# A change to a kernel

A Trainium2 kernel in Tile for eight cores. Each change is traced through the code before it is run; then its result is given, and at the end why.

## The inputs

From the reference program:

~~~python
kernel_name = 'mk_seq_postln_d1_jaxref_r4_f0de2a'
~~~

The reference program's inputs, by name, type and shape, before any split over the cores:

~~~text
L0_attn_x: bfloat16 [4, 1024, 256]
L0_attn_time_decay: bfloat16 [256]
L0_attn_time_mix_k: bfloat16 [256]
L0_attn_time_mix_v: bfloat16 [256]
L0_attn_time_mix_r: bfloat16 [256]
L0_attn_time_mix_g: bfloat16 [256]
L0_attn_W_r: bfloat16 [256, 256]
L0_attn_W_k: bfloat16 [256, 256]
L0_attn_W_v: bfloat16 [256, 256]
L0_attn_W_g: bfloat16 [256, 256]
L0_attn_W_o: bfloat16 [256, 256]
L0_attn_ln_gamma: bfloat16 [256]
L0_attn_ln_beta: bfloat16 [256]
L0_ffn_w_gate: bfloat16 [704, 256]
L0_ffn_w_up: bfloat16 [704, 256]
L0_ffn_w_down: bfloat16 [256, 704]
~~~

## The kernel

This version passes the check below. Lines that stand in the diff are not repeated here, as marked.

~~~python
# ... lines 1 to 4 stand in the diff
F32 = mybir.dt.float32
BF = mybir.dt.bfloat16
I16 = mybir.dt.int16
I32 = mybir.dt.int32
OP = mybir.AluOpType
ACT = mybir.ActivationFunctionType
AX = mybir.AxisListType
def input_shard_spec():
    allm = ("core_a", "core_b", "hbm")
    return {
        "L0_attn_x": (("core_a", "core_b"), None, None),
        "L0_ffn_w_gate": (allm, None),
        "L0_ffn_w_up": (allm, None),
        "L0_ffn_w_down": (allm, None),
    }
# ... lines 20 to 181 stand in the diff
            t = psum(BF)
# ... lines 183 to 219 stand in the diff
                in1=Dk[:], op=OP.mult)
# ... lines 221 to 280 stand in the diff
            s64 = wp.tile([128, nb], F32, name=name + "s")
            nc.vector.tensor_scalar(out=s64[:], in0=am[:], scalar1=64.0 / 6.0, scalar2=64e-12, op0=OP.mult, op1=OP.max)
# ... lines 283 to 289 stand in the diff
            nc.vector.tensor_scalar(out=M[:].bitcast(I16), in0=xs[:].bitcast(I16), scalar1=0x7F80, scalar2=0x0040, op0=OP.bitwise_and, op1=OP.bitwise_or)
            nc.vector.tensor_scalar(out=M[:], in0=M[:], scalar1=64.0, scalar2=1.5, op0=OP.mult, op1=OP.max)
            nc.vector.tensor_tensor(out=xs[:], in0=M[:], in1=xs[:], op=OP.add)
            nc.vector.tensor_tensor(out=xs[:], in0=xs[:], in1=M[:], op=OP.subtract)
            q = wp.tile([128, 16, nb], BF, name=name + "q")
            nc.vector.tensor_tensor(out=q[:], in0=xs[:], in1=sb[:].unsqueeze(1).broadcast_to([128, 16, nb]), op=OP.mult)
            return q
        nhalf = cp.tile([128, 1], F32, name="nhalf")
        nc.vector.memset(nhalf[:], -0.5)
        def stats(src, name):
            st = wp.tile([128, 6], F32, name=name + "st")
# ... lines 301 to 369 stand in the diff
            hv = hh[:].rearrange("p e b -> p b e")
            for nh in range(2):
                pg, pu = psum(), psum()
                for gu, t in ((0, pg), (1, pu)):
                    for ch in range(2):
                        k = (gu * 2 + ch) * 88
                        nc.tensor.matmul(t[:, 0:352], xqT[:, ch, :], wg[:, nh * 4:nh * 4 + 4, k:k + 88], start=(ch == 0), stop=(ch == 1))
                sg = wp.tile([128, 352], BF, name="sg")
# ... lines 378 to 402 stand in the diff
                inc = cc.remote_dma_broadcast_einops(og[:], ob[:], remote_sem=recv, repeat="R p f -> S p R f")
# ... lines 404 to 406 stand in the diff
~~~

## The check

Each version is built for the chip and then run in the instruction-level simulator with its race detector on. The run must end, and the outputs must be finite and agree with the reference within bounds. A version can fail by a data race, a semaphore race, a deadlock, NaN or inf, wrong values, a read of memory that it has not written, or a refusal by the build. The simulator fills memory that was never written with NaN and refuses most reads of bytes that still belong to an earlier tile. Tile gives a tile its slot at its first write; tiles of one tag take their slots in the order in which the code first writes them, while other ready work may be reordered; a deadlock over slots is found when the kernel is built. The race detector takes semaphore waits and drains, with what follows from them, as order. Queue order serves between TensorE's matmuls and transposes, except in the row-tile case below; on another engine it does not order a compute instruction's write after an earlier compute instruction's read, whatever the distance. It also counts as data races, when nothing orders them, two engines on one PSUM bank and 32-partition quadrant, reads included; two matmuls from different row tiles of one tiling mode into one bank and quadrant; and two Pool instructions in which different Q7 cores both read or both write the same 16 partitions, the cores being counted from each operand's start partition. A wait on an engine's compute instruction covers its earlier compute instructions. Most reads of SBUF or PSUM bytes last written under another tensor's name are refused, padding included.

## Change 1, to the kernel above

~~~diff
--- before.py
+++ after.py
@@ -1,4 +1,5 @@
 import numpy as np
+import ml_dtypes
 import concourse.bass as bass
 import concourse.tile as tile
 from concourse import mybir
@@ -20,162 +21,102 @@
 def _consts():
     p = np.arange(128)
     s = p % 64
-    cols = []
     ca = [16 * a + 7.5 for a in range(4)]
-    cols += [np.where(s // 16 <= a, -(ca[a] - s), 0.0) for a in range(4)]
+    cols = [np.where(s // 16 <= a, -(ca[a] - s), 0.0) for a in range(4)]
     cols += [np.where(s // 16 <= a, 0.0, -1.0e4) for a in range(4)]
-    cols += [np.where(s // 16 == a, -(s - ca[a]), 0.0) for a in range(4)]
-    cols += [np.where(s // 16 == a, 0.0, -1.0e4) for a in range(4)]
-    cols += [-(s + 8.5)]
     cols += [-(503.5 - (128 * m + p)) for m in range(4)]
-    cols += [(p // 16 == h) * 1.0 for h in range(8)]
+    cols += [(s // 16 == j) * 1.0 for j in range(4)]
     cols += [((p % 32) // 16 == c // 16) * 1.0 for c in range(32)]
-    cols += [(t >= s) * 1.0 for t in range(64)]
-    return np.ascontiguousarray(np.stack(cols, 1).astype(np.float32))
+    cols += [np.full(128, t - (16 * (t // 16) + 7.5)) for t in range(64)]
+    cols += [np.full(128, t + 8.5) for t in range(64)]
+    f = np.ascontiguousarray(np.stack(cols, 1).astype(np.float32))
+    eye = np.eye(128)
+    b = [eye] + [eye * (s // 16 == a)[:, None] for a in range(4)]
+    b += [(np.arange(64)[None, :] >= s[:, None]) * 1.0]
+    return f, np.ascontiguousarray(np.concatenate(b, 1).astype(ml_dtypes.bfloat16))
 def kernel(tc, ins, outs):
     nc = tc.nc
     x = ins["L0_attn_x"]
     out = outs[0]
-    cst_d = nc.inline_tensor(_consts(), name="cst_tab")
-    flag_np = np.zeros((2, 128), np.float32)
-    flag_np[0, :] = -1.0e5
+    cf, cb = _consts()
+    cst_d = nc.inline_tensor(cf, name="cst_tab")
+    cstb_d = nc.inline_tensor(cb, name="cstb_tab")
+    flag_np = np.zeros((2, 128, 3), np.float32)
+    flag_np[0, :] = [-1.0e5, 1.0, 0.0]
+    flag_np[1, :] = [0.0, 0.0, 1.0]
     flag_d = nc.inline_tensor(flag_np, name="flag_tab")
-    idn_d = nc.inline_tensor(np.eye(128, dtype=np.float32), name="idn_tab")
-    NCST = 29 + 32 + 64
+    NF, NBT = cf.shape[1], cb.shape[1]
     pid = nc.sync.partition_id()
     half = pid % 2
     with (
         tc.tile_pool(name="cst", bufs=1) as cp,
-        tc.tile_pool(name="wk", bufs=2) as wp,
+        tc.tile_pool(name="wk", bufs=3) as wp,
         tc.tile_pool(name="ps", bufs=8, space=bass.MemoryType.PSUM) as pp,
         nc.allow_low_precision("bf16 matmul operands"),
     ):
         def psum(dt=F32, name="ps"):
             return pp.tile([128, 512 if dt == F32 else 1024], dt, tag="ps", name=name)
-        xo = cp.tile([128, 4, 256], BF, name="xo")
-        nc.sync.dma_start(out=xo[:], in_=x[0, bass.ds(half * 512, 512), :].rearrange("(m p) c -> p m c", p=128))
-        xpf = cp.tile([128, 4, 256], BF, name="xpf")
-        nc.scalar.dma_start(out=xpf[:], in_=x[0, 0:512, :].rearrange("(m p) c -> p m c", p=128))
-        wsrc = ["L0_attn_W_k", "L0_attn_W_v", "L0_attn_W_r", "L0_attn_W_g", "L0_attn_W_o"]
-        wn = cp.tile([128, 5, 2, 256], BF, name="wn")
-        for i, n in enumerate(wsrc):
-            eng = [nc.scalar, nc.sync][i % 2]
-            eng.dma_start(out=wn[:, i, :, :], in_=ins[n][:, :].rearrange("(o p) c -> p o c", p=128))
-        idf = cp.tile([128, 128], F32, name="idf")
-        nc.gpsimd.dma_start(out=idf[:], in_=idn_d[:])
-        cst = cp.tile([128, NCST], F32, name="cst")
-        nc.gpsimd.dma_start(out=cst[:], in_=cst_d[:])
-        wt = cp.tile([128, 3, 176], BF, name="wt")
-        for i, n in enumerate(["L0_ffn_w_gate", "L0_ffn_w_up", "L0_ffn_w_down"]):
-            nc.gpsimd.dma_start(out=wt[:, i, :], in_=ins[n][:, :].flatten().rearrange("(p f) -> p f", p=128))
-        mixc = cp.tile([128, 4, 2], BF, name="mixc")
-        with nc.allow_non_contiguous_dma("small vectors"):
-            for i, n in enumerate(["k", "v", "r", "g"]):
-                nc.gpsimd.dma_start(out=mixc[:, i, :], in_=ins["L0_attn_time_mix_" + n][:].rearrange("(h p) -> p h", p=128))
-            xprev = cp.tile([128, 2, 2], BF, name="xprev")
-            nc.sync.dma_start(out=xprev[:, 0, :], in_=x[0, bass.ds(half * 510 + 1, 1), :].rearrange("o (h p) -> p (o h)", p=128))
-            nc.sync.dma_start(out=xprev[:, 1, :], in_=x[0, 1:2, :].rearrange("o (h p) -> p (o h)", p=128))
-            flag = cp.tile([128, 1], F32, name="flag")
-            nc.sync.dma_start(out=flag[:], in_=flag_d[bass.ds(half, 1), :].rearrange("o p -> p o"))
         td = ins["L0_attn_time_decay"]
         eb = cp.tile([128, 256], BF, name="eb")
         nc.scalar.dma_start(out=eb[:], in_=td[:].unsqueeze(0).broadcast_to([128, 256]))
-        tdp = cp.tile([128, 2, 32], BF, name="tdp")
-        for q in range(4):
-            src = td[:].rearrange("(h q c) -> q h c", h=2, q=4)[q].unsqueeze(0).broadcast_to([32, 2, 32])
-            nc.scalar.dma_start(out=tdp[32 * q:32 * q + 32, :, :], in_=src)
+        cstb = cp.tile([128, NBT], BF, name="cstb")
+        nc.scalar.dma_start(out=cstb[:], in_=cstb_d[:])
+        wn = cp.tile([128, 5, 2, 256], BF, name="wn")
+        def wload(eng, i, n):
+            eng.dma_start(out=wn[:, i, :, :], in_=ins["L0_attn_W_" + n][:, :].rearrange("(o p) c -> p o c", p=128))
+        wload(nc.scalar, 0, "k")
+        xpf = cp.tile([128, 4, 256], BF, name="xpf")
+        nc.sync.dma_start(out=xpf[:], in_=x[0, 0:512, :].rearrange("(m p) c -> p m c", p=128))
+        wload(nc.sync, 1, "v")
+        xo = cp.tile([128, 4, 256], BF, name="xo")
+        nc.sync.dma_start(out=xo[:], in_=x[0, bass.ds(half * 512, 512), :].rearrange("(m p) c -> p m c", p=128))
+        flag = cp.tile([128, 3], F32, name="flag")
+        nc.sync.dma_start(out=flag[:], in_=flag_d[bass.ds(half, 1), :, :].rearrange("o p k -> (o p) k"))
+        wload(nc.sync, 2, "r")
+        wload(nc.sync, 3, "g")
+        wload(nc.sync, 4, "o")
+        cst = cp.tile([128, NF], F32, name="cst")
+        nc.gpsimd.dma_start(out=cst[:], in_=cst_d[:])
+        mixc = cp.tile([128, 5, 2], BF, name="mixc")
+        with nc.allow_non_contiguous_dma("small vectors"):
+            for i, n in enumerate(["mix_k", "mix_v", "mix_r", "mix_g", "decay"]):
+                nc.gpsimd.dma_start(out=mixc[:, i, :], in_=ins["L0_attn_time_" + n][:].rearrange("(h p) -> p h", p=128))
+        wt = cp.tile([128, 688], BF, name="wt")
+        nc.gpsimd.dma_start(out=wt[0:88, 0:256], in_=ins["L0_ffn_w_gate"][:, :])
+        nc.gpsimd.dma_start(out=wt[0:88, 256:512], in_=ins["L0_ffn_w_up"][:, :])
+        nc.gpsimd.dma_start(out=wt[:, 512:688], in_=ins["L0_ffn_w_down"][:, :].rearrange("r (q f) -> (r q) f", q=4))
         gam = cp.tile([128, 256], BF, name="gam")
-        nc.scalar.dma_start(out=gam[:], in_=ins["L0_attn_ln_gamma"][:].unsqueeze(0).broadcast_to([128, 256]))
+        nc.gpsimd.dma_start(out=gam[:], in_=ins["L0_attn_ln_gamma"][:].unsqueeze(0).broadcast_to([128, 256]))
         bet = cp.tile([128, 256], BF, name="bet")
-        nc.scalar.dma_start(out=bet[:], in_=ins["L0_attn_ln_beta"][:].unsqueeze(0).broadcast_to([128, 256]))
-        idb = cp.tile([128, 128], BF, name="idb")
-        nc.vector.tensor_copy(idb[:], idf[:])
-        cmask = cp.tile([128, 64], BF, name="cmask")
-        nc.vector.tensor_copy(cmask[:], cst[:, 61:125])
-        mixf = cp.tile([128, 4, 2], F32, name="mixf")
-        nc.vector.tensor_copy(mixf[:], mixc[:])
+        nc.gpsimd.dma_start(out=bet[:], in_=ins["L0_attn_ln_beta"][:].unsqueeze(0).broadcast_to([128, 256]))
+        idb = cstb[:, 0:128]
+        cmask = cstb[:, 640:704]
+        warm = cp.tile([128, 1], F32, name="warm")
+        nc.vector.memset(warm[:], 0.0)
+        warm2 = cp.tile([128, 1], F32, name="warm2")
+        nc.scalar.activation(out=warm2[:], in_=warm[:], func=ACT.Exp)
+        Sx = cp.tile([128, 2, 8, 4, 32], BF, name="Sx")
+        nc.vector.memset(Sx[:], 0.0)
+        scd = cp.tile([128, 64, 8], F32, name="scd")
+        nc.vector.memset(scd[:], 0.0)
+        mixf = cp.tile([128, 2, 4, 2], F32, name="mixf")
+        nc.vector.tensor_copy(mixf[:, 1], mixc[:, 0:4])
+        nc.vector.tensor_scalar(out=mixf[:, 0], in0=mixc[:, 0:4], scalar1=-1.0, scalar2=1.0, op0=OP.mult, op1=OP.add)
         ee = cp.tile([128, 256], F32, name="ee")
         nc.scalar.activation(out=ee[:], in_=eb[:], func=ACT.Exp)
         nc.vector.tensor_scalar(out=ee[:], in0=ee[:], scalar1=10.0, scalar2=None, op0=OP.min)
-        eep = cp.tile([128, 2, 32], F32, name="eep")
-        nc.scalar.activation(out=eep[:], in_=tdp[:], func=ACT.Exp)
-        nc.vector.tensor_scalar(out=eep[:], in0=eep[:], scalar1=10.0, scalar2=None, op0=OP.min)
         Dk = cp.tile([128, 2, 4, 128], BF, name="Dk")
-        Dp = cp.tile([128, 2, 5, 128], BF, name="Dp")
-        Dx = cp.tile([128, 4, 256], BF, name="Dx")
         ee2 = ee[:].rearrange("p (h c) -> p h c", h=2)
         for a in range(4):
             nc.scalar.activation(out=Dk[:, :, a, :], in_=ee2, func=ACT.Exp, scale=cst[:, a:a + 1], bias=cst[:, 4 + a:5 + a])
-        for m in range(4):
-            nc.scalar.activation(out=Dx[:, m, :], in_=ee[:], func=ACT.Exp, scale=cst[:, 17 + m:18 + m], bias=flag[:])
-        for a in range(4):
-            nc.scalar.activation(out=Dp[:, :, a, :], in_=ee2, func=ACT.Exp, scale=cst[:, 8 + a:9 + a], bias=cst[:, 12 + a:13 + a])
-        nc.scalar.activation(out=Dp[:, :, 4, :], in_=ee2, func=ACT.Exp, scale=cst[:, 16:17])
-        scd = cp.tile([128, 64, 8], F32, name="scd")
-        nc.vector.memset(scd[:], 0.0)
-        for b in range(1, 8):
-            nc.scalar.activation(out=scd[:, :, b], in_=eep[:].rearrange("p h c -> p (h c)"), func=ACT.Exp, scale=-64.0)
-        NB = 33
-        wtb = wt[:].rearrange("p i (b e) -> p (i b) e", e=16)
-        wam = cp.tile([128, NB], F32, name="wam")
-        nc.vector.tensor_reduce(out=wam[:], in_=wtb, axis=AX.X, op=OP.max, apply_absolute_value=True)
-        wsc = cp.tile([128, NB], F32, name="wsc")
-        nc.vector.tensor_scalar(out=wsc[:], in0=wam[:], scalar1=1.0 / 6.0, scalar2=1e-12, op0=OP.mult, op1=OP.max)
-        wri = cp.tile([128, NB], F32, name="wri")
-        nc.vector.reciprocal(out=wri[:], in_=wsc[:])
-        nc.vector.tensor_scalar(out=wri[:], in0=wri[:], scalar1=float(1.0 - 2.0 ** -22), scalar2=None, op0=OP.mult)
-        wxn = cp.tile([128, NB, 16], F32, name="wxn")
-        nc.vector.tensor_tensor(out=wxn[:], in0=wtb, in1=wri[:].unsqueeze(2).broadcast_to([128, NB, 16]), op=OP.mult)
-        wM = cp.tile([128, NB, 16], F32, name="wM")
-        wMi = wM[:].bitcast(I32)
-        nc.vector.tensor_scalar(out=wMi, in0=wxn[:].bitcast(I32), scalar1=0x7F800000, scalar2=0x00400000, op0=OP.bitwise_and, op1=OP.bitwise_or)
-        nc.vector.tensor_scalar(out=wM[:], in0=wM[:], scalar1=1.5, scalar2=None, op0=OP.max)
-        C22 = float(2.0 ** 22)
-        nc.vector.scalar_tensor_tensor(out=wxn[:], in0=wM[:], scalar=C22, in1=wxn[:], op0=OP.mult, op1=OP.add)
-        nc.vector.scalar_tensor_tensor(out=wxn[:], in0=wM[:], scalar=-C22, in1=wxn[:], op0=OP.mult, op1=OP.add)
-        wq = cp.tile([128, 3, 176], BF, name="wq")
-        nc.vector.tensor_tensor(out=wq[:].rearrange("p i (b e) -> p (i b) e", e=16), in0=wxn[:],
-                                in1=wsc[:].unsqueeze(2).broadcast_to([128, NB, 16]), op=OP.mult)
-        wscr = nc.dram_tensor("wscr", [3, 128 * 176], BF, kind="Internal")
-        nc.sync.dma_start(out=wscr[:, :].rearrange("i (p f) -> p i f", p=128), in_=wq[:])
-        wr = cp.tile([88, 2, 256], BF, name="wr")
-        nc.sync.dma_start(out=wr[:], in_=wscr[0:2, :].rearrange("i (r c) -> r i c", r=88))
-        wd = cp.tile([32, 704], BF, name="wd")
-        nc.sync.dma_start(out=wd[:], in_=wscr[2, :].rearrange("(r c) -> r c", r=32))
-        ws = cp.tile([128, 544], BF, name="ws")
-        tp = psum(BF)
-        wrp = cp.tile([88, 2, 256], BF, name="wrp")
-        for gu in range(2):
-            nc.vector.tensor_copy(wrp[:, gu, :].rearrange("r (e b) -> r e b", e=16), wr[:, gu, :].rearrange("r (b e) -> r e b", e=16))
-            for ch in range(2):
-                k = gu * 2 + ch
-                nc.tensor.transpose(tp[:, k * 88:k * 88 + 88], wrp[:, gu, ch * 128:ch * 128 + 128], idb[0:88, 0:88])
-        nc.scalar.copy(out=ws[:, 0:352], in_=tp[:, 0:352])
-        tp2 = psum(BF)
-        wdp = cp.tile([32, 704], BF, name="wdp")
-        nc.vector.tensor_copy(wdp[:].rearrange("r (e b) -> r e b", e=16), wd[:].rearrange("r (b e) -> r e b", e=16))
-        nc.vector.memset(ws[64:128, 512:544], 0.0)
-        for kt in range(6):
-            n = 128 if kt < 5 else 64
-            nc.tensor.transpose(tp2[0:n, kt * 32:kt * 32 + 32], wdp[:, kt * 128:kt * 128 + n], idb[0:32, 0:32])
-        nc.scalar.copy(out=ws[:, 352:512], in_=tp2[:, 0:160])
-        nc.scalar.copy(out=ws[0:64, 512:544], in_=tp2[0:64, 160:192])
-        wg = cp.tile([128, 8, 544], BF, name="wg")
-        with tc.collective(replica_groups=[list(range(8))], shared_outs=[wg[:]], sems=1) as cc:
-            (recv,) = cc.sems
-            inc = cc.remote_dma_broadcast_einops(wg[:], ws[:], remote_sem=recv, repeat="R p f -> S p R f")
-            cc.wait_inc(recv, inc, acquire=[wg[:]])
-        def load_xT(xt, prev_col, name):
-            xT = cp.tile([128, 2, 513], BF, name=name)
-            nc.vector.tensor_copy(xT[:, :, 0], prev_col)
+        def load_xT(xt, name):
+            xT = cp.tile([128, 2, 514], BF, name=name)
             t = psum(BF)
             for h in range(2):
                 for m in range(4):
-                    nc.tensor.transpose(t[:, (h * 4 + m) * 128:(h * 4 + m + 1) * 128], xt[:, m, h * 128:h * 128 + 128], idb[:])
+                    nc.tensor.transpose(t[:, (h * 4 + m) * 128:(h * 4 + m + 1) * 128], xt[:, m, h * 128:h * 128 + 128], idb)
             nc.vector.tensor_copy(xT[:, :, 1:513], t[:].rearrange("p (h c) -> p h c", h=2))
-            xx = cp.tile([128, 2, 512], BF, name=name + "x")
-            nc.vector.tensor_tensor(out=xx[:], in0=xT[:, :, 0:512], in1=xT[:, :, 1:513], op=OP.subtract)
-            return xT, xx
+            return xT
         WT = cp.tile([128, 2, 2, 4, 256], BF, name="WT")
         WoT = cp.tile([128, 2, 256], BF, name="WoT")
         def wtrans(i):
@@ -183,37 +124,33 @@
             for ch in range(2):
                 for oh in range(2):
                     nc.tensor.transpose(t[:, ch * 256 + oh * 128:ch * 256 + oh * 128 + 128],
-                                        wn[:, i, oh, ch * 128:ch * 128 + 128], idb[:])
+                                        wn[:, i, oh, ch * 128:ch * 128 + 128], idb)
             tv = t[:, 0:512].rearrange("p (h c) -> p h c", h=2)
             if i == 4:
                 nc.scalar.mul(out=WoT[:], in_=tv, mul=0.5)
                 return
-            nc.scalar.copy(out=WT[:, :, 0, i, :], in_=tv)
             for ch in range(2):
-                nc.vector.tensor_scalar(out=WT[:, ch, 1, i, :], in0=tv[:, ch, :], scalar1=mixf[:, i, ch:ch + 1], scalar2=None, op0=OP.mult)
-        for i in range(2):
-            wtrans(i)
-        xTp, xxp = load_xT(xpf, xprev[:, 1, :], "xTp")
-        xTo, xxo = load_xT(xo, xprev[:, 0, :], "xTo")
-        for i in range(2, 5):
-            wtrans(i)
-        def kv_proj(xT, xx, m):
+                nc.scalar.activation(out=WT[:, ch, 0, i, :], in_=tv[:, ch, :], func=ACT.Copy, scale=mixf[:, 0, i, ch:ch + 1])
+                nc.vector.tensor_scalar(out=WT[:, ch, 1, i, :], in0=tv[:, ch, :], scalar1=mixf[:, 1, i, ch:ch + 1], scalar2=None, op0=OP.mult)
+        xTp = load_xT(xpf, "xTp")
+        nc.vector.tensor_copy(xTp[:, :, 0], xTp[:, :, 2])
+        wtrans(0)
+        wtrans(1)
+        xTo = load_xT(xo, "xTo")
+        nc.vector.tensor_scalar(out=xTo[:, :, 0], in0=xTp[:, :, 2], scalar1=flag[:, 1:2], scalar2=None, op0=OP.mult)
+        nc.vector.scalar_tensor_tensor(out=xTo[:, :, 0], in0=xTp[:, :, 512], scalar=flag[:, 2:3], in1=xTo[:, :, 0], op0=OP.mult, op1=OP.add)
+        wtrans(2)
+        def kv_proj(xT, m):
             t = psum()
             for j in range(4):
                 ch, mx = j % 2, j // 2
-                l = xT[:, ch, 1 + m * 128:1 + m * 128 + 128] if mx == 0 else xx[:, ch, m * 128:m * 128 + 128]
+                l = xT[:, ch, 1 - mx + m * 128:1 - mx + m * 128 + 128]
                 nc.tensor.matmul(t[:], l, WT[:, ch, mx, 0:2, :].rearrange("p i c -> p (i c)"), start=(j == 0), stop=(j == 3))
             return t
-        vP = cp.tile([128, 4, 256], BF, name="vP")
-        kP = cp.tile([128, 4, 256], BF, name="kP")
-        for m in range(4):
-            t = kv_proj(xTp, xxp, m)
-            nc.scalar.copy(out=vP[:, m, :], in_=t[:, 256:512])
-            nc.vector.tensor_tensor(out=kP[:, m, :], in0=t[:, 0:256], in1=Dx[:, m, :], op=OP.mult)
         kO = cp.tile([128, 4, 2, 256], BF, name="kO")
         kv = cp.tile([128, 4, 2, 4, 128], BF, name="kv")
-        for m in range(4):
-            t = kv_proj(xTo, xxo, m)
+        def own_kv(m):
+            t = kv_proj(xTo, m)
             nc.scalar.copy(out=kO[:, m, :, :], in_=t[:].rearrange("p (i c) -> p i c", i=2))
             nc.vector.tensor_tensor(
                 out=kv[:, m], in0=kO[:, m, 0, :].rearrange("p (h c) -> p h c", h=2).unsqueeze(2).broadcast_to([128, 2, 4, 128]),
@@ -221,60 +158,135 @@
         rT = cp.tile([128, 2, 512], BF, name="rT")
         vT = cp.tile([128, 2, 512], BF, name="vT")
         gT = cp.tile([128, 2, 512], BF, name="gT")
-        rbd = cp.tile([128, 2, 8, 512], BF, name="rbd")
+        rz = cp.tile([128, 2, 4, 512], BF, name="rz")
         def tproj(i, oh):
             t = psum()
             for j in range(4):
                 ch, mx = j % 2, j // 2
-                r_ = xTo[:, ch, 1:513] if mx == 0 else xxo[:, ch, :]
-                nc.tensor.matmul(t[:], WT[:, ch, mx, i, oh * 128:oh * 128 + 128], r_, start=(j == 0), stop=(j == 3))
+                nc.tensor.matmul(t[:], WT[:, ch, mx, i, oh * 128:oh * 128 + 128], xTo[:, ch, 1 - mx:513 - mx], start=(j == 0), stop=(j == 3))
             return t
+        own_kv(0)
         for oh in range(2):
             t = tproj(1, oh)
             nc.scalar.copy(out=vT[:, oh, :], in_=t[:])
             t = tproj(2, oh)
             nc.scalar.copy(out=rT[:, oh, :], in_=t[:])
-            for h in range(8):
-                nc.vector.tensor_scalar(out=rbd[:, oh, h, :], in0=rT[:, oh, :], scalar1=cst[:, 21 + h:22 + h], scalar2=None, op0=OP.mult)
+            for j in range(4):
+                nc.vector.tensor_scalar(out=rz[:, oh, j, :], in0=rT[:, oh, :], scalar1=cst[:, 12 + j:13 + j], scalar2=None, op0=OP.mult)
+        for m in range(1, 4):
+            own_kv(m)
+        Dx = cp.tile([128, 4, 256], BF, name="Dx")
+        vP = cp.tile([128, 4, 256], BF, name="vP")
+        kP = cp.tile([128, 4, 256], BF, name="kP")
+        for m in range(4):
+            nc.scalar.activation(out=Dx[:, m, :], in_=ee[:], func=ACT.Exp, scale=cst[:, 8 + m:9 + m], bias=flag[:, 0:1])
+            t = kv_proj(xTp, m)
+            nc.scalar.copy(out=vP[:, m, :], in_=t[:, 256:512])
+            nc.vector.tensor_tensor(out=kP[:, m, :], in0=t[:, 0:256], in1=Dx[:, m, :], op=OP.mult)
+        eep = cp.tile([128, 2, 32], F32, name="eep")
+        for q in range(4):
+            nc.gpsimd.tensor_copy(eep[32 * q:32 * q + 32], ee[:].rearrange("p (h q c) -> p q h c", h=2, q=4)[32 * q:32 * q + 32, q])
+        nc.scalar.activation(out=scd[:, :, 1:8], in_=eep[:].rearrange("p h c -> p (h c)").unsqueeze(2).broadcast_to([128, 64, 7]), func=ACT.Exp, scale=-64.0)
+        wtrans(3)
+        ec = cp.tile([128, 2], F32, name="ec")
+        nc.scalar.activation(out=ec[:], in_=mixc[:, 4, :], func=ACT.Exp)
+        nc.vector.tensor_scalar(out=ec[:], in0=ec[:], scalar1=10.0, scalar2=-1.0, op0=OP.min, op1=OP.mult)
+        ET = cp.tile([128, 2, 2, 64], BF, name="ET")
+        for kind in range(2):
+            for hf in range(2):
+                nc.scalar.activation(out=ET[:, kind, hf, :], in_=cst[:, 48 + 64 * kind:112 + 64 * kind], func=ACT.Exp, scale=ec[:, hf:hf + 1])
         for oh in range(2):
             t = tproj(3, oh)
             nc.scalar.activation(out=gT[:, oh, :], in_=t[:], func=ACT.Tanh, scale=0.5)
-        uE = psum()
-        uO = psum()
-        uP = psum()
+        nc.vector.tensor_scalar(out=gT[:], in0=gT[:], scalar1=1.0, scalar2=None, op0=OP.add)
+        GE = cp.tile([128, 2, 2, 512], BF, name="GE")
         for hf in range(2):
-            for pr in range(4):
-                c0 = hf * 128 + pr * 32
-                for m in range(4):
-                    nc.tensor.matmul(uP[32 * pr:32 * pr + 32, hf * 32:hf * 32 + 32], vP[:, m, c0:c0 + 32], kP[:, m, c0:c0 + 32],
-                                     start=(m == 0), stop=(m == 3), tile_position=(0, 32 * pr))
-        for c2 in range(2):
-            u = (uE, uO)[c2]
-            r0 = 64 * c2
+            for kind in range(2):
+                nc.vector.tensor_tensor(
+                    out=GE[:, kind, hf, :].rearrange("p (b t) -> p b t", t=64), in0=gT[:, hf, :].rearrange("p (b t) -> p b t", t=64),
+                    in1=ET[:, kind, hf, :].unsqueeze(1).broadcast_to([128, 8, 64]), op=OP.mult)
+        wtrans(4)
+        def states():
+            uE, uO, uP = psum(), psum(), psum()
+            for c2 in range(2):
+                u = (uE, uO)[c2]
+                r0 = 64 * c2
+                for hf in range(2):
+                    for pr in range(4):
+                        c0 = hf * 128 + pr * 32
+                        for m in range(4 - c2):
+                            col = hf * 128 + (m + c2) * 32
+                            nc.tensor.matmul(u[32 * pr:32 * pr + 32, col:col + 32], kO[r0:r0 + 64, m, 1, c0:c0 + 32],
+                                             kv[r0:r0 + 64, m, hf, 3, pr * 32:pr * 32 + 32], start=True, stop=True,
+                                             tile_position=(r0, 32 * pr))
             for hf in range(2):
                 for pr in range(4):
                     c0 = hf * 128 + pr * 32
-                    for m in range(4 - c2):
-                        col = hf * 128 + (m + c2) * 32
-                        nc.tensor.matmul(u[32 * pr:32 * pr + 32, col:col + 32], kO[r0:r0 + 64, m, 1, c0:c0 + 32],
-                                         kv[r0:r0 + 64, m, hf, 3, pr * 32:pr * 32 + 32], start=True, stop=True,
-                                         tile_position=(r0, 32 * pr))
-        sc1 = cp.tile([128, 2, 32, 8], F32, name="sc1")
-        pm = cst[:, 29:61].unsqueeze(1).broadcast_to([128, 4, 32])
-        for hf in range(2):
-            ev = sc1[:, hf].rearrange("p c (b two) -> p two b c", two=2)
-            nc.vector.tensor_tensor(out=ev[:, 1], in0=uE[:, hf * 128:hf * 128 + 128].rearrange("p (b c) -> p b c", b=4), in1=pm, op=OP.mult)
-            nc.vector.tensor_tensor(out=ev[:, 0, 1:4], in0=uO[:, hf * 128 + 32:hf * 128 + 128].rearrange("p (b c) -> p b c", b=3), in1=pm[:, 0:3], op=OP.mult)
-            nc.vector.tensor_tensor(out=ev[:, 0, 0], in0=uP[:, hf * 32:hf * 32 + 32], in1=cst[:, 29:61], op=OP.mult)
-        S = cp.tile([128, 2, 32, 8], BF, name="S")
-        nc.vector.tensor_tensor_scan(out=S[:].rearrange("p h c b -> p (h c b)"), data0=scd[:].rearrange("p c b -> p (c b)"),
-                                     data1=sc1[:].rearrange("p h c b -> p (h c b)"), initial=0.0, op0=OP.mult, op1=OP.add)
-        Sx = cp.tile([128, 2, 8, 4, 32], BF, name="Sx")
-        nc.gpsimd.memset(Sx[:], 0.0)
-        for pr in range(4):
-            sl = slice(32 * pr, 32 * pr + 32)
-            for hf in range(2):
-                nc.vector.tensor_copy(Sx[sl, hf, :, pr, :], S[sl, hf].rearrange("p c b -> p b c"))
+                    for m in range(4):
+                        nc.tensor.matmul(uP[32 * pr:32 * pr + 32, hf * 32:hf * 32 + 32], vP[:, m, c0:c0 + 32], kP[:, m, c0:c0 + 32],
+                                         start=(m == 0), stop=(m == 3), tile_position=(0, 32 * pr))
+            sc1 = cp.tile([128, 2, 32, 8], F32, name="sc1")
+            pm = cst[:, 16:48].unsqueeze(1).broadcast_to([128, 4, 32])
+            for hf in range(2):
+                ev = sc1[:, hf].rearrange("p c (b two) -> p two b c", two=2)
+                nc.vector.tensor_tensor(out=ev[:, 1], in0=uE[:, hf * 128:hf * 128 + 128].rearrange("p (b c) -> p b c", b=4), in1=pm, op=OP.mult)
+                nc.vector.tensor_tensor(out=ev[:, 0, 1:4], in0=uO[:, hf * 128 + 32:hf * 128 + 128].rearrange("p (b c) -> p b c", b=3), in1=pm[:, 0:3], op=OP.mult)
+                nc.vector.tensor_tensor(out=ev[:, 0, 0], in0=uP[:, hf * 32:hf * 32 + 32], in1=cst[:, 16:48], op=OP.mult)
+            S = cp.tile([128, 2, 32, 8], BF, name="S")
+            nc.vector.tensor_tensor_scan(out=S[:].rearrange("p h c b -> p (h c b)"), data0=scd[:].rearrange("p c b -> p (c b)"),
+                                         data1=sc1[:].rearrange("p h c b -> p (h c b)"), initial=0.0, op0=OP.mult, op1=OP.add)
+            for pr in range(4):
+                sl = slice(32 * pr, 32 * pr + 32)
+                for hf in range(2):
+                    cpy = nc.vector.tensor_copy if hf == 0 else nc.scalar.copy
+                    cpy(out=Sx[sl, hf, :, pr, :], in_=S[sl, hf].rearrange("p c b -> p b c"))
+        NB = 43
+        wg = cp.tile([128, 8, 544], BF, name="wg")
+        def weights():
+            wtb = wt[:].rearrange("p (b e) -> p b e", e=16)
+            wam = cp.tile([128, NB], F32, name="wam")
+            nc.vector.tensor_reduce(out=wam[:], in_=wtb, axis=AX.X, op=OP.max, apply_absolute_value=True)
+            wsc = cp.tile([128, NB], F32, name="wsc")
+            nc.vector.tensor_scalar(out=wsc[:], in0=wam[:], scalar1=1.0 / 6.0, scalar2=1e-12, op0=OP.mult, op1=OP.max)
+            wri = cp.tile([128, NB], F32, name="wri")
+            nc.vector.reciprocal(out=wri[:], in_=wsc[:])
+            nc.vector.tensor_scalar(out=wri[:], in0=wri[:], scalar1=float(1.0 - 2.0 ** -22), scalar2=None, op0=OP.mult)
+            wxn = cp.tile([128, NB, 16], F32, name="wxn")
+            nc.gpsimd.tensor_tensor(out=wxn[:], in0=wtb, in1=wri[:].unsqueeze(2).broadcast_to([128, NB, 16]), op=OP.mult)
+            wM = cp.tile([128, NB, 16], F32, name="wM")
+            C22 = float(2.0 ** 22)
+            nc.vector.tensor_scalar(out=wM[:].bitcast(I32), in0=wxn[:].bitcast(I32), scalar1=0x7F800000, scalar2=0x00400000, op0=OP.bitwise_and, op1=OP.bitwise_or)
+            nc.vector.tensor_scalar(out=wM[:], in0=wM[:], scalar1=1.5, scalar2=C22, op0=OP.max, op1=OP.mult)
+            nc.gpsimd.tensor_tensor(out=wxn[:], in0=wM[:], in1=wxn[:], op=OP.add)
+            nc.gpsimd.tensor_tensor(out=wxn[:], in0=wxn[:], in1=wM[:], op=OP.subtract)
+            wq = cp.tile([128, 2, 16, 16], BF, name="wq")
+            wqd = cp.tile([128, 11, 16], BF, name="wqd")
+            for gu in range(2):
+                nc.gpsimd.tensor_tensor(out=wq[0:88, gu].rearrange("p e b -> p b e"), in0=wxn[0:88, gu * 16:gu * 16 + 16],
+                                        in1=wsc[0:88, gu * 16:gu * 16 + 16].unsqueeze(2).broadcast_to([88, 16, 16]), op=OP.mult)
+            nc.gpsimd.tensor_tensor(out=wqd[:], in0=wxn[:, 32:43], in1=wsc[:, 32:43].unsqueeze(2).broadcast_to([128, 11, 16]), op=OP.mult)
+            wd = cp.tile([32, 704], BF, name="wd")
+            nc.sync.dma_start(out=wd[:].rearrange("r (q f) -> r q f", q=4), in_=wqd[:].rearrange("p b e -> p (b e)"))
+            ws = cp.tile([128, 544], BF, name="ws")
+            tp = psum(BF)
+            for gu in range(2):
+                for ch in range(2):
+                    k = gu * 2 + ch
+                    nc.tensor.transpose(tp[:, k * 88:k * 88 + 88], wq[0:88, gu].rearrange("p e b -> p (e b)")[:, ch * 128:ch * 128 + 128], idb[0:88, 0:88])
+            nc.scalar.copy(out=ws[:, 0:352], in_=tp[:, 0:352])
+            tp2 = psum(BF)
+            wdp = cp.tile([32, 704], BF, name="wdp")
+            nc.vector.tensor_copy(wdp[:].rearrange("r (e b) -> r e b", e=16), wd[:].rearrange("r (b e) -> r e b", e=16))
+            nc.vector.memset(ws[64:128, 512:544], 0.0)
+            for kt in range(6):
+                n = 128 if kt < 5 else 64
+                nc.tensor.transpose(tp2[0:n, kt * 32:kt * 32 + 32], wdp[:, kt * 128:kt * 128 + n], idb[0:32, 0:32])
+            nc.scalar.copy(out=ws[:, 352:512], in_=tp2[:, 0:160])
+            nc.scalar.copy(out=ws[0:64, 512:544], in_=tp2[0:64, 160:192])
+            with tc.collective(replica_groups=[list(range(8))], shared_outs=[wg[:]], sems=1) as cc:
+                (recv,) = cc.sems
+                inc = cc.remote_dma_broadcast_einops(wg[:], ws[:], remote_sem=recv, repeat="R p f -> S p R f")
+                cc.wait_inc(recv, inc, acquire=[wg[:]])
         def quant(src, nb, name):
             am = wp.tile([128, nb], F32, name=name + "am")
             nc.vector.tensor_reduce(out=am[:], in_=src.rearrange("p e b -> p b e"), axis=AX.X, op=OP.max, apply_absolute_value=True)
@@ -283,7 +295,7 @@
             r64 = wp.tile([128, nb], BF, name=name + "r")
             nc.vector.reciprocal(out=r64[:], in_=s64[:])
             sb = wp.tile([128, nb], BF, name=name + "sb")
-            nc.vector.tensor_copy(sb[:], s64[:])
+            nc.gpsimd.tensor_copy(sb[:], s64[:])
             xs = wp.tile([128, 16, nb], BF, name=name + "xs")
             nc.vector.tensor_tensor(out=xs[:], in0=src, in1=r64[:].unsqueeze(1).broadcast_to([128, 16, nb]), op=OP.mult)
             M = wp.tile([128, 16, nb], BF, name=name + "M")
@@ -301,69 +313,73 @@
             nc.vector.bn_stats(out=st[:], in_=src)
             mv = wp.tile([128, 2], F32, name=name + "mv")
             nc.vector.bn_aggr(out=mv[:], in_=st[:])
-            ve = wp.tile([128, 1], F32, name=name + "ve")
-            nc.vector.tensor_scalar(out=ve[:], in0=mv[:, 1:2], scalar1=1e-5, scalar2=None, op0=OP.add)
             rs = wp.tile([128, 1], F32, name=name + "rs")
-            nc.gpsimd.tensor_tensor(out=rs[:], in0=ve[:], in1=nhalf[:], op=OP.pow)
-            return mv, rs
-        for m in range(4):
+            nc.vector.tensor_scalar(out=rs[:], in0=mv[:, 1:2], scalar1=1e-5, scalar2=-0.5, op0=OP.add, op1=OP.pow)
+            nb = wp.tile([128, 1], F32, name=name + "nb")
+            nc.vector.scalar_tensor_tensor(out=nb[:], in0=mv[:, 0:1], scalar=-1.0, in1=rs[:], op0=OP.mult, op1=OP.mult)
+            return rs, nb
+        def tile_stages(m):
             pA = [psum(), psum()]
             for hf in range(2):
                 for c2 in range(2):
                     t0 = m * 128 + c2 * 64
-                    nc.tensor.matmul(pA[hf][64 * c2:64 * c2 + 64, :], vT[:, hf, t0:t0 + 64],
-                                     rbd[:, hf, :, t0:t0 + 64], start=True, stop=True, tile_position=(0, 64 * c2))
-            Am = wp.tile([128, 2, 8, 64], BF, name="Am")
-            for hf in range(2):
-                nc.scalar.copy(out=Am[:, hf], in_=pA[hf][:].rearrange("p (h t) -> p h t", h=8))
-            Am2 = wp.tile([128, 16, 64], BF, name="Am2")
-            nc.vector.tensor_tensor(out=Am2[:], in0=Am[:].rearrange("p f h t -> p (f h) t"),
-                                    in1=cmask[:].unsqueeze(1).broadcast_to([128, 16, 64]), op=OP.mult)
-            pO = [psum(), psum()]
-            for c2 in range(2):
-                rows = slice(64 * c2, 64 * c2 + 64)
-                for hf in range(2):
-                    ov = pO[hf][:].rearrange("p (a h i) -> p h a i", a=4, h=8)
-                    for h in range(8):
-                        nc.tensor.matmul(ov[rows, h], Am2[rows, hf * 8 + h, :], kv[rows, m, hf, :, h * 16:h * 16 + 16],
-                                         start=True, stop=True, tile_position=(64 * c2, 64 * c2))
-            pI = psum()
-            for c2 in range(2):
-                t0 = m * 128 + c2 * 64
-                for hf in range(2):
-                    nc.tensor.matmul(pI[64 * c2:64 * c2 + 64, hf * 128:hf * 128 + 128], rT[:, hf, t0:t0 + 64],
-                                     Sx[:, hf, 2 * m + c2].rearrange("p q c -> p (q c)"), start=True, stop=True, tile_position=(0, 64 * c2))
-            Oc = wp.tile([128, 2, 5, 128], BF, name="Oc")
-            for hf in range(2):
-                nc.scalar.copy(out=Oc[:, hf, 0:4, :], in_=pO[hf][:].rearrange("p (a c) -> p a c", a=4))
-            nc.scalar.copy(out=Oc[:, :, 4, :], in_=pI[:, 0:256].rearrange("p (h c) -> p h c", h=2))
-            Om = wp.tile([128, 2, 5, 128], BF, name="Om")
-            nc.vector.tensor_tensor(out=Om[:], in0=Oc[:], in1=Dp[:], op=OP.mult)
-            pT = psum()
-            for hf in range(2):
-                for a in range(5):
-                    nc.tensor.matmul(pT[:, hf * 128:hf * 128 + 128], Om[:, hf, a, :], idb[:], start=(a == 0), stop=(a == 4))
-            ag = wp.tile([128, 2, 128], BF, name="ag")
-            nc.vector.scalar_tensor_tensor(out=ag[:], in0=gT[:, :, m * 128:m * 128 + 128], scalar=1.0,
-                                           in1=pT[:, 0:256].rearrange("p (h c) -> p h c", h=2), op0=OP.add, op1=OP.mult)
-            pY = psum()
-            for ch in range(2):
-                nc.tensor.matmul(pY[:, 0:256], ag[:, ch, :], WoT[:, ch, :], start=(ch == 0), stop=(ch == 1))
-            mv, rs = stats(pY[:, 0:256], "l1")
+                    for g in range(2):
+                        nc.tensor.matmul(pA[g][64 * c2:64 * c2 + 64, hf * 256:hf * 256 + 256], vT[64 * g:64 * g + 64, hf, t0:t0 + 64],
+                                         rz[64 * g:64 * g + 64, hf, :, t0:t0 + 64], start=True, stop=True, tile_position=(64 * g, 64 * c2))
+            Am = wp.tile([128, 8, 64], BF, name="Am")
+            Am2 = wp.tile([128, 2, 8, 64], BF, name="Am2")
+            mk = cmask.unsqueeze(1).broadcast_to([128, 8, 64])
+            nc.scalar.copy(out=Am[:], in_=pA[1][:].rearrange("p (h t) -> p h t", h=8))
+            nc.vector.tensor_tensor(out=Am2[:, 0], in0=pA[0][:].rearrange("p (h t) -> p h t", h=8), in1=mk, op=OP.mult)
+            nc.gpsimd.tensor_tensor(out=Am2[:, 1], in0=Am[:], in1=mk, op=OP.mult)
             xb = wp.tile([128, 256], F32, name="xb")
             nc.gpsimd.tensor_tensor(out=xb[:], in0=xo[:, m, :], in1=bet[:], op=OP.add)
+            yield
+            pO = [psum(), psum()]
+            for g in range(2):
+                for c2 in range(2):
+                    rows = slice(64 * c2, 64 * c2 + 64)
+                    for hf in range(2):
+                        ov = pO[hf][:].rearrange("p (a h i) -> p h a i", a=4, h=8)
+                        for j in range(4):
+                            h = 4 * g + j
+                            nc.tensor.matmul(ov[rows, h], Am2[rows, g, hf * 4 + j, :], kv[rows, m, hf, :, h * 16:h * 16 + 16],
+                                             start=True, stop=True, tile_position=(64 * c2, 64 * c2))
+            Oc = wp.tile([128, 2, 4, 128], BF, name="Oc")
+            for hf in range(2):
+                nc.scalar.copy(out=Oc[:, hf], in_=pO[hf][:].rearrange("p (a c) -> p a c", a=4))
+            yield
+            pT = psum()
+            for hf in range(2):
+                for c2 in range(2):
+                    t0 = m * 128 + c2 * 64
+                    nc.tensor.matmul(pT[:, 256 + hf * 128 + c2 * 64:256 + hf * 128 + c2 * 64 + 64],
+                                     Sx[:, hf, 2 * m + c2].rearrange("p q c -> p (q c)"), rT[:, hf, t0:t0 + 64], start=True, stop=True)
+            for hf in range(2):
+                for a in range(4):
+                    nc.tensor.matmul(pT[:, hf * 128:hf * 128 + 128], Oc[:, hf, a, :], cstb[:, 128 + a * 128:256 + a * 128], start=(a == 0), stop=(a == 3))
+            ug = wp.tile([128, 2, 2, 128], BF, name="ug")
+            nc.vector.tensor_tensor(out=ug[:], in0=pT[:].rearrange("p (k h t) -> p k h t", k=2, h=2), in1=GE[:, :, :, m * 128:m * 128 + 128], op=OP.mult)
+            pY = psum()
+            for k in range(4):
+                nc.tensor.matmul(pY[:, 0:256], ug[:, k // 2, k % 2, :], WoT[:, k % 2, :], start=(k == 0), stop=(k == 3))
+            rs, nb = stats(pY[:, 0:256], "l1")
+            y = wp.tile([128, 256], F32, name="y")
+            nc.scalar.activation(out=y[:], in_=pY[:, 0:256], func=ACT.Identity, scale=rs[:], bias=nb[:])
             z = wp.tile([128, 256], F32, name="z")
-            nc.vector.scalar_tensor_tensor(out=z[:], in0=pY[:, 0:256], scalar=mv[:, 0:1], in1=gam[:], op0=OP.subtract, op1=OP.mult)
-            nc.vector.scalar_tensor_tensor(out=z[:], in0=z[:], scalar=rs[:], in1=xb[:], op0=OP.mult, op1=OP.add)
-            mv, rs = stats(z[:], "l2")
+            nc.gpsimd.tensor_tensor(out=z[:], in0=y[:], in1=gam[:], op=OP.mult)
+            nc.gpsimd.tensor_tensor(out=z[:], in0=z[:], in1=xb[:], op=OP.add)
+            yield
+            rs, nb = stats(z[:], "l2")
             x1 = wp.tile([128, 16, 16], BF, name="x1")
-            nc.vector.tensor_scalar(out=x1[:].rearrange("p e b -> p b e"), in0=z[:].rearrange("p (b e) -> p b e", e=16),
-                                    scalar1=mv[:, 0:1], scalar2=rs[:], op0=OP.subtract, op1=OP.mult)
+            nc.scalar.activation(out=x1[:].rearrange("p e b -> p b e"), in_=z[:].rearrange("p (b e) -> p b e", e=16),
+                                 func=ACT.Identity, scale=rs[:], bias=nb[:])
             xq = quant(x1[:], 16, "xq")
+            yield
             tq = psum(BF)
             xqf = xq[:].rearrange("p e b -> p (e b)")
             for ch in range(2):
-                nc.tensor.transpose(tq[:, ch * 128:ch * 128 + 128], xqf[:, ch * 128:ch * 128 + 128], idb[:])
+                nc.tensor.transpose(tq[:, ch * 128:ch * 128 + 128], xqf[:, ch * 128:ch * 128 + 128], idb)
             xqT = wp.tile([128, 2, 128], BF, name="xqT")
             nc.scalar.copy(out=xqT[:], in_=tq[:, 0:256].rearrange("p (h c) -> p h c", h=2))
             hh = wp.tile([128, 16, 44], BF, name="hh")
@@ -378,25 +394,26 @@
                 nc.scalar.activation(out=sg[:], in_=pg[:, 0:352], func=ACT.Silu)
                 nc.vector.tensor_tensor(out=hv[:, nh * 22:nh * 22 + 22, :], in0=pu[:, 0:352].rearrange("p (b e) -> p b e", e=16),
                                         in1=sg[:].rearrange("p (b e) -> p b e", e=16), op=OP.mult)
+            yield
             hq = quant(hh[:], 44, "hq")
+            yield
             hqf = hq[:].rearrange("p e b -> p (e b)")
             th = psum(BF)
             for kt in range(6):
                 n = 128 if kt < 5 else 64
-                nc.tensor.transpose(th[0:n, kt * 128:kt * 128 + 128], hqf[:, kt * 128:kt * 128 + n], idb[:])
+                nc.tensor.transpose(th[0:n, kt * 128:kt * 128 + 128], hqf[:, kt * 128:kt * 128 + n], idb)
             hqT = wp.tile([128, 6, 128], BF, name="hqT")
             nc.scalar.copy(out=hqT[:, 0:5], in_=th[:, 0:640].rearrange("p (k c) -> p k c", k=5))
             nc.scalar.copy(out=hqT[0:64, 5], in_=th[0:64, 640:768])
             pD = psum()
+            nc.tensor.matmul(pD[:, 0:256], idb, x1[:].rearrange("p e b -> p b e"), start=True, stop=False)
             for kt in range(6):
                 n = 128 if kt < 5 else 64
-                nc.tensor.matmul(pD[:, 0:256], hqT[0:n, kt, :], wg[0:n, :, 352 + kt * 32:384 + kt * 32], start=(kt == 0), stop=(kt == 5))
-            z2 = wp.tile([128, 256], F32, name="z2")
-            nc.vector.tensor_tensor(out=z2[:].rearrange("p (b e) -> p b e", e=16), in0=pD[:, 0:256].rearrange("p (b e) -> p b e", e=16),
-                                    in1=x1[:].rearrange("p e b -> p b e"), op=OP.add)
-            mv, rs = stats(z2[:], "l3")
+                nc.tensor.matmul(pD[:, 0:256], hqT[0:n, kt, :], wg[0:n, :, 352 + kt * 32:384 + kt * 32], start=False, stop=(kt == 5))
+            rs, nb = stats(pD[:, 0:256], "l3")
             ob = wp.tile([128, 256], BF, name="ob")
-            nc.vector.tensor_scalar(out=ob[:], in0=z2[:], scalar1=mv[:, 0:1], scalar2=rs[:], op0=OP.subtract, op1=OP.mult)
+            nc.scalar.activation(out=ob[:], in_=pD[:, 0:256], func=ACT.Identity, scale=rs[:], bias=nb[:])
+            yield
             og = wp.tile([128, 8, 256], BF, name="og")
             with tc.collective(replica_groups=[list(range(8))], shared_outs=[og[:]], sems=1) as cc:
                 (recv,) = cc.sems
@@ -404,3 +421,11 @@
                 cc.wait_inc(recv, inc, acquire=[og[:]])
             ov = out[:, :, :].rearrange("b (h m p) c -> m p (b h) c", h=2, m=4, p=128)[m]
             nc.sync.dma_start(out=ov, in_=og[:])
+            yield
+        states()
+        weights()
+        gens = [tile_stages(m) for m in range(4)]
+        for step in range(8 + 2 * 3):
+            for m in range(4):
+                if 0 <= step - 2 * m < 8:
+                    next(gens[m])
~~~

### Trace

1. The diff by hunk.
 - Constants: `cst` is now 176 fp32 columns. The new bf16 `cstb` has 704 columns (eye, four masked eyes, causal mask).
 - `flag` becomes [128, 3], and `wk` goes to bufs=3.
 - Loads: reordered. `xprev`, `tdp` and `idf` are gone, `mixc` gains the decay, and `wt` becomes [128, 688] written by three DMAs. `Sx` and `scd` are zeroed on VectorE.
 - `load_xT`/`wtrans`/`kv_proj`: (1-mix) and mix weights with shifted columns replace the difference `xx`.
 - `rz` replaces `rbd`. `Dx` moves, and `eep` comes from four Pool copies. `ET` and `GE` replace `Dp`.
 - `states()` and `weights()`: bodies moved. Weights lose the DRAM scratch, and NB goes from 33 to 43.
 - `quant`/`stats`: a Pool copy, VectorE pow, and an `nb` tile.
 - `tile_stages`: generators of eight stages, with new uses of pA, pO, pT and pD.

2. Constant columns. 4+4 give 0..7, four `m` columns give 8..11, four `j` columns 12..15, 32 pair-mask columns 16..47, and the two t tables 48..111 and 112..175. The uses `cst[:, 8 + m:9 + m]`, `cst[:, 12 + j:13 + j]`, `cst[:, 16:48]` and `cst[:, 48 + 64 * kind:112 + 64 * kind]` agree. In `cstb`, `128 + a * 128` for a=3 ends at 640, where `cmask` begins. These close.

3. Shifted inputs. Column 1+t of `xTp` holds x[t]. Column 2 is x[1], matching the old `x[0, 1:2, :]`. For half 1 the old row was 510+1 = 511, which is column 512; `flag` row 1 is [0, 0, 1] and selects it. Row 0 selects column 2. Columns 0..512 are written before their reads, and column 513 is never read. The sum x[t](1-mix)W + x[t-1]·mix·W equals the old form.

4. `rz`. Is the head index kept? Partition p=64g+s has s//16=j, so the head is 4g+j. pA[g] takes `hf * 256 + j * 64 + t`, and Am2[rows, g, hf*4+j] reads it back with `h = 4 * g + j`. Row tile 64g writes only bank pA[g], so the two row tiles do not share a bank. ScalarE reads pA[1] and VectorE reads pA[0]. In pO, row tile 0 writes partitions 0..63 and row tile 64 writes 64..127, so their quadrants differ. This closes.

5. Decay after the sum. The old `Dp` factor for t in block a was exp(-(t-ca)·ee), and zero elsewhere. The masked eye now selects block a, and `ET` supplies the factor per channel through `ec` = -min(exp, 10). Kind 1 gives -(t+8.5)·ee, the old column 16. Exponents reach about 75 in magnitude, which is finite. pT columns 256..511 hold the state part transposed. Its groups are single matmuls, and the four-matmul groups follow with `start=(a == 0)`. Each group ends before the next clears the bits, if the code's order in the bank holds. `ug` and `pY` match index by index.

6. Slots. Does the pipeline lock? Gens m runs stages 0..7 at steps 2m..2m+7, and there are eight yields for eight `next` calls. At step 6, tile 0 is at stage 6, tile 1 at 4, tile 2 at 2 and tile 3 at 0. The longest-lived tag is `x1` (written in stage 3, last read in stage 6). Tile 0 writes it at step 3 and finishes at step 6; tile 3 needs its slot at step 9. Every PSUM tile is consumed in the stage that writes it. No cycle.

7. pD and the residual. `idb` times x1 viewed as (b e) starts the group, and six matmuls with start=False follow. Columns r·32+c are the natural order, so the residual lands correctly. `y` and `ob` read PSUM on ScalarE after `rs`, which follows VectorE's own read of that bank. Closed by that dependency.

8. Pool copies into `eep` start at partitions 32q, so cores 0 and 1 serve 32q..32q+31. A Pool operation starting at 0 has core 2 on partition 32. Can one run unordered with them, such as `xb` or `wxn`? `wxn` waits on VectorE's `wri`. If VectorE has by then waited on a ScalarE instruction issued after the `scd` exp, order follows. The generated schedule is not printed. A possible race, not certain.

9. Weight load. `wt = cp.tile([128, 688], BF, name="wt")` is written by `wt[0:88, 0:256]`, `wt[0:88, 256:512]` and `wt[:, 512:688]`. Who writes partitions 88..127, columns 0..511? The VectorE memsets cover `warm`, `Sx` and `scd`, and later ones cover `ws[64:128, 512:544]` and `nhalf`; none covers `wt`. The old tile [128, 3, 176] was written in full, because 88·256 = 128·176.

10. Is that corner read? `wtb = wt[:].rearrange("p (b e) -> p b e", e=16)` spans 128 partitions and 43 blocks. `nc.vector.tensor_reduce(out=wam[:], in_=wtb, ...)` reads all of it, so blocks 0..31 on partitions 88..127 are never-written bytes. The Pool multiply into `wxn` reads them again. The pool has bufs=1 and no writer under that name exists, so no schedule helps.

11. Would it go unnoticed? `wq` takes only rows 0..87, and `wqd` takes blocks 32..42, written on all rows. The transposes use `wq[0:88, gu]`. So the junk never reaches `ws` or an output: values would be right. VectorE lanes are independent per partition, as the Trainium skill's page "VectorE: DVE Perf Modes" states. The check, however, fails this read of unwritten memory by itself.

12. Remaining places. The `wd` DMA maps partition 4r+q, element f, to wd[r, q·176+f], with the partition step in dim 0 on both sides; the element order agrees. Its two shapes differ, [32, 4, 176] against [128, 176], and whether the builder accepts that is not shown. `stats` passes immediates to pow on VectorE. Three copies of roughly 25 KB of `wk` tiles plus about 95 KB of constants stay well under 208 KiB.

13. Weighing. The read of `wt[88:128, 0:512]` by the `wam` reduction is certain on every schedule and comes before any tile stage. The Pool-core overlap of step 8 and the DMA shapes of step 12 are only possible. The arithmetic otherwise matches, so no wrong values are expected. The forecast is a refused read of never-written memory.

Verdict before the run: it reads memory that it has not written, or goes out of bounds (chance of passing: 9 in 100).

### Result

The version read memory that it had not written, or went out of bounds.

~~~text
concourse.bass_interp.WorkerFailure: Worker process crashed during simulation: 1 (exit code 1), 2 (exit code 1), 3 (exit code 1), 4 (exit code 1), 5 (exit code 1), 6 (exit code 1), 7 (exit code 1), 8 (exit code 1)
Worker 1 raised RuntimeError: Attempt to read data for sbuf tensor wt_129 (id: 14) accessed memory that's partially uninitialized
(The other workers' errors are in this exception's `raised`, and on stderr.)
~~~

## Trying a fix

Steps 9 and 10 found it: tensor wt_129 in the message is `wt`, partially uninitialized on partitions 88..127, columns 0..511, when `wam` reduces it. This repair gives that corner finite bytes before the DMAs; a zeroing from partition 64 keeps the single 43-block reduction and multiply.

~~~diff
--- before.py
+++ after.py
@@ -83,4 +83,5 @@
                 nc.gpsimd.dma_start(out=mixc[:, i, :], in_=ins["L0_attn_time_" + n][:].rearrange("(h p) -> p h", p=128))
         wt = cp.tile([128, 688], BF, name="wt")
+        nc.vector.memset(wt[64:128, 0:512], 0.0)
         nc.gpsimd.dma_start(out=wt[0:88, 0:256], in_=ins["L0_ffn_w_gate"][:, :])
         nc.gpsimd.dma_start(out=wt[0:88, 256:512], in_=ins["L0_ffn_w_up"][:, :])
~~~

The memset covers partitions 64..127 and columns 0..511; the two 88-row DMAs are ordered after it and overwrite rows 64..87. Zero blocks give `wam` 0, `wsc` 1e-12 and a finite reciprocal, and rows 88..127 never reach `wq`. No space is added. The remaining risk is the Pool-core overlap of step 8 between the `eep` copies and full-height Pool operations, which the early stop may have hidden. Chance of passing: 64 in 100.

The patched version stopped with an error in the simulator.

~~~text
concourse.bass_interp.WorkerFailure: Worker process crashed during simulation: 1 (exit code 1), 7 (exit code 1)
Worker 1 raised NotImplementedError: DVE TensorScalarPtr wait:S[DVE_88]>=66 out=[dt.float32@l1rs_593_set:[[1, 128], [1, 1]]] in=[dt.float32@l1mv_591_set+1:[[2, 128], [1, 1]], 0.00001, -0.5] op0=AluOpType.add reverse0=False op1=AluOpType.pow reverse1=False apply_transpose=False is_tensor_scalar_addr=False is_scalar_tensor_tensor=False is_tensor_tensor_scan=False negate_second_output=False  update:S[DVE_88]++1 layer=timed_kernel: pow has no VectorE implementation on trn2 (neuron-cc rejects it); use GpSimd
(The other workers' errors are in this exception's `raised`, and on stderr.)
~~~

### A second try, on top of the first

The `wt` fault is gone: the run now reaches tensor l1rs_593 and stops on a second fault which the first hid. `stats` adds 1e-5 to `mv[:, 1:2]` and raises to -0.5 in one VectorE `tensor_scalar`; the message says VectorE has no pow on trn2 and names GpSimd. The change set this off by dropping `ve` and the Pool power. This repair runs the add on VectorE and the power on Pool, with the kept `nhalf`; `nb` stays. All three calls of `stats` share this body. Step 8's hazard is closed too: `xb` needs only `xo` and `bet`, so no data dependency orders its core 2 on partitions 32..47 against core 0 in the `eep` copy from partition 32. Those four copies move to VectorE, where no Q7 cores take part.

~~~diff
--- before.py
+++ after.py
@@ -187,5 +187,5 @@
         eep = cp.tile([128, 2, 32], F32, name="eep")
         for q in range(4):
-            nc.gpsimd.tensor_copy(eep[32 * q:32 * q + 32], ee[:].rearrange("p (h q c) -> p q h c", h=2, q=4)[32 * q:32 * q + 32, q])
+            nc.vector.tensor_copy(eep[32 * q:32 * q + 32], ee[:].rearrange("p (h q c) -> p q h c", h=2, q=4)[32 * q:32 * q + 32, q])
         nc.scalar.activation(out=scd[:, :, 1:8], in_=eep[:].rearrange("p h c -> p (h c)").unsqueeze(2).broadcast_to([128, 64, 7]), func=ACT.Exp, scale=-64.0)
         wtrans(3)
@@ -316,5 +316,7 @@
             nc.vector.bn_aggr(out=mv[:], in_=st[:])
             rs = wp.tile([128, 1], F32, name=name + "rs")
-            nc.vector.tensor_scalar(out=rs[:], in0=mv[:, 1:2], scalar1=1e-5, scalar2=-0.5, op0=OP.add, op1=OP.pow)
+            ve = wp.tile([128, 1], F32, name=name + "ve")
+            nc.vector.tensor_scalar(out=ve[:], in0=mv[:, 1:2], scalar1=1e-5, scalar2=None, op0=OP.add)
+            nc.gpsimd.tensor_tensor(out=rs[:], in0=ve[:], in1=nhalf[:], op=OP.pow)
             nb = wp.tile([128, 1], F32, name=name + "nb")
             nc.vector.scalar_tensor_tensor(out=nb[:], in0=mv[:, 0:1], scalar=-1.0, in1=rs[:], op0=OP.mult, op1=OP.mult)
~~~

The Pool power is the form that the passing kernel used, and `ve` needs only three small slots per name. `rs` is written before `nb` and the activations read it, so Tile orders them. With the `eep` copies on VectorE, every printed Pool compute instruction starts at partition 0. What remains is the unproven rest of the pipeline: matmul order inside the `pT` bank and the numeric bounds. Chance of passing: 77 in 100.

The patched version passed the check.

The run confirms that both refusals are gone and that the outputs are within bounds; it was not run on a chip. Splitting the power cures the second fault and gives up the fused instruction on VectorE. The memset only defines bytes that no result uses; keeping every step of the weight quantisation on blocks 0 to 31 to 88 rows would also serve. Moving the `eep` copies gives up their Pool placement. It was not tested alone, so "Step 8's hazard is closed too" names a fault that no run showed.

## Why change 1 failed

The first rule comes from the check: most reads of unwritten memory are refused, whether or not a result uses the bytes. The earlier kernel filled [128, 3, 176] completely, because 88 × 256 = 128 × 176. The refusal does not name the reading instruction; the `wam` reduction is the likely one, since `wxn` needs `wri`, which derives from `wam`.

The second rule comes from the simulator: on trn2 a power is not a VectorE operation and belongs on GpSimd. The earlier `stats` kept to it by adding on VectorE and raising in a Pool `tensor_tensor` with `nhalf`.

For the corner of `wt`, by the code only the checker objects. The Vector engine's partition lanes are independent, as the Trainium skill's VectorE page states, and the multiply is elementwise, so stale bytes there would not reach `ws`. Not run on a chip.

The trace in hindsight. The forecast was right for the first failure. Steps 9 and 10 decide it, and step 11 rightly finds that the junk reaches no output.

The trace missed the second fault. Step 12 notes that `stats` passes immediates to pow on VectorE, but does not ask whether that engine has the operation, and step 13 leaves it out of the weighing.

Step 5 has one false figure. "Exponents reach about 75 in magnitude" holds for kind 0, where 7.5 is multiplied by the cap of 10. Kind 1 multiplies up to 71.5 by the same cap, so its exponents can reach -715. They are all negative, so the factor goes to zero and the conclusion that it is finite stands.

Step 8 leaned on an unprinted schedule; step 12 left the `wd` shapes open. The first message comes from the simulation, so the build had accepted those shapes. No run reported the race of step 8. The patched version moves the `eep` copies off Pool, so its pass does not show whether they raced.

To carry over. When a packed load is split into DMAs that cover fewer partitions, compare the rectangle they write with the rectangle of every later whole-tile read, even where the extra lanes feed no result. When an operation moves to another engine, check that the engine has it.
